# A change to a kernel

A Trainium2 kernel in raw Bass. Each change is traced through the code before it is run; then its result is given, and at the end why.

## The inputs

From the reference program:

~~~python
kernel_name = 'mk_seq_preln_d1_jaxref_r8_125f78'
~~~

The reference program's inputs, by name, type and shape:

~~~text
L0_attn_x: float32 [1, 2048, 128]
L0_attn_W_qkv: float32 [128, 3072]
L0_attn_b_qkv: float32 [3072]
L0_attn_W_out: float32 [1024, 128]
L0_attn_b_out: float32 [128]
L0_ffn_Wq: float32 [128, 128]
L0_ffn_bq: float32 [128]
L0_ffn_Wk: float32 [128, 128]
L0_ffn_bk: float32 [128]
L0_ffn_Wv: float32 [128, 128]
L0_ffn_bv: float32 [128]
L0_ffn_Wo: float32 [128, 128]
L0_ffn_bo: float32 [128]
L0_ffn_router_w: float32 [128, 1]
L0_ffn_router_b: float32 [1]
L0_ffn_W1: float32 [4, 128, 512]
L0_ffn_b1: float32 [4, 512]
L0_ffn_W2: float32 [4, 512, 128]
L0_ffn_b2: float32 [4, 128]
L0_ffn_ln1_g: float32 [128]
L0_ffn_ln1_b: float32 [128]
L0_ffn_ln2_g: float32 [128]
L0_ffn_ln2_b: float32 [128]
~~~

## The kernel

This version passes the check below. Parts that the changes do not touch are left out, as marked.

~~~python
from contextlib import ExitStack
import numpy as np
import concourse.bass as bass
from concourse import mybir
F32 = mybir.dt.float32
F32R = mybir.dt.float32r
I32 = mybir.dt.int32
ACT = mybir.ActivationFunctionType
ALU = mybir.AluOpType
AX = mybir.AxisListType
S = 2048
DM = 128
NT = S // 128
CW = 512
NC = S // CW
QT = CW // 128
EPS = 1e-5
H1, D1 = 16, 64
PAIRS = H1 // 2
STEPS1 = NT // 2
SCALE1 = D1 ** -0.5
H2, D2 = 16, 8
GROUPS = H2 // 4
STEPS2 = NT
SCALE2 = D2 ** -0.5
VW = 16
MROW = 3 * D2
E, FF = 4, 512
FT = FF // 128
LOADS1, LOADS3 = 6, 2 + 6 + E + 1
RING = 3
MAX1_STEPS = 6
EARLY1 = 4 * (STEPS1 - MAX1_STEPS)
TILES1 = [(h, q, k) for h in range(2) for q in range(QT) for k in range(NC)]
def side_items1(c):
    steps = [[] for _ in range(STEPS1)]
    for n, t in enumerate(TILES1[EARLY1:]):
        steps[n // 4].append(("max", *t))
    for n, t in enumerate(TILES1[:EARLY1]):
        steps[MAX1_STEPS + n // 4].append(("early", *t))
    for step, at, it in ((0, 1, ("acc7", 0)), (0, 3, ("acc7", 1)), (1, 1, ("accs", 0)), (1, 3, ("accs", 1)),
                         (3, 2, ("sums",)), (4, 3, ("y", 0)), (5, 3, ("y", 1))):
        steps[step].insert(at, it)
    steps[2].insert(2, ("Q",))
    for step, it in {0: [(4, ("K", 0)), (6, ("K", 1))], 1: [(4, ("K", 2)), (6, ("K", 3))],
                     2: [(3 + v, ("V", v)) for v in range(4)], 3: []}[c]:
        steps[step].append(it)
    steps[MAX1_STEPS].insert(0, ("mred",))
    steps[MAX1_STEPS].insert(2, ("fin",))
    steps[STEPS1 - 1].insert(2, ("acc6", 0))
    steps[STEPS1 - 1].append(("acc6", 1))
    return steps
END1 = [("acc7", 0), ("acc7", 1), ("accs", 0), ("accs", 1), ("sums",), ("y", 0), ("y", 1)]
DVE_ONLY = ("mred", "acc6", "acc7", "accs")
MAX2_STEPS = 13
EARLY2 = 4 * (STEPS2 - MAX2_STEPS)
TILES2 = [(h, q, k) for h in range(4) for q in range(QT) for k in range(NC)]
def side_items2(c, first):
    steps = [[] for _ in range(STEPS2)]
    for n, t in enumerate(TILES2[EARLY2:]):
        steps[n // 4].append(("max", *t))
    for n, t in enumerate(TILES2[:EARLY2]):
        steps[MAX2_STEPS + n // 4].append(("early", *t))
    steps[MAX2_STEPS].insert(0, ("mred",))
    steps[MAX2_STEPS].insert(3, ("fin",))
    if not first:
        steps[1].append(("o",))
    steps[3].append(("Q",))
    for step, it in {0: [(6, ("K", 0)), (10, ("K", 1))], 1: [(6, ("K", 2)), (10, ("K", 3))], 2: [(6, ("V",))], 3: []}[c]:
        steps[step].append(it)
    return steps
def on_pe(items):
    return [x for x in items if x[0] not in DVE_ONLY]
def uses_of(side_items, body, end=()):
    at, n = {}, 0
    for k in range(2 * NC):
        for items in side_items(k):
            for it in on_pe(items):
                at[(k, *it)] = n
                n += 1
    for it in on_pe(end):
        at[("end", *it)] = n
        n += 1
    assert n == body, (n, body)
    return at
def share(items, n):
    return [items[len(items) * k // n:len(items) * (k + 1) // n] for k in range(n)]
def build(nc, x, w_pairs, wout_pairs, bqk_pairs, bv_pairs, b_out, pos, w_groups, bqk_groups, bv_groups,
          coefs, w_o, b_o, router_w, router_b, w1, b1, w2, b2, ln1_g, ln1_b, ln2_g, ln2_b, identity, out):
    ctx = ExitStack()
    with ctx:
        def sb(name, shape, dt=F32):
            return ctx.enter_context(nc.sbuf_tensor(name, shape, dt))
        def sem(name):
            return ctx.enter_context(nc.semaphore(name))
        ka = sb("ka", [128, 2, 2, S], F32R)
        kb = sb("kb", [128, 2, 2, S], F32R)
        qa = sb("qa", [128, NC, 2, CW], F32R)
        qb = sb("qb", [128, NC, 2, CW], F32R)
        k4 = ka[:, :, 0, :]
        q4 = kb[:].rearrange("p a h n -> p (a h n)").rearrange("p (c h n) -> p c h n", c=NC, h=4)
        v1 = sb("v1", [128, 2, NT, 128])
        v1_flat = v1[:].rearrange("p a t n -> p (a t n)")
        v2_flat = v1_flat[:, 0:2 * NT * 4 * VW]
        v2 = v2_flat.rearrange("p (a t h n) -> p a t h n", a=2, t=NT, h=4)
        w1_sb = v1_flat[:, NT * 128:2 * NT * 128].rearrange("p (e n) -> p e n", e=E)
        prob = sb("prob", [128, 2, 4, 2, CW])
        accp = sb("accp", [128, 2, 2, CW])
        o2 = accp[:].rearrange("p a b n -> p (a b n)").rearrange("p (t n) -> p t n", t=NT)
        accs = sb("accs", [128, 2, CW])
        oraw = sb("oraw", [128, 2, CW])
# ... lines 112 to 114 left out
        pos_sb = sb("pos_sb", [128, S])
        s_sb = pos_sb[:].rearrange("p (t n) -> p t n", t=NT)
        x1 = sb("x1", [128, NT, DM])
        xnt = sb("xnt", [128, S])
        w_sb = sb("w_sb", [128, 2, 384])
        wout_sb = sb("wout_sb", [128, 2, DM])
        bqk_sb = sb("bqk_sb", [128, 2, 2])
        bv_sb = sb("bv_sb", [128, 2, 128])
# ... lines 123 to 125 left out
        zero = sb("zero", [128, 1])
        row_sb = sb("row_sb", [128, DM])
        mxp = sb("mxp", [128, 16, NC])
        mxp1 = [mxp[:, 0:8], mxp[:, 8:16]]
        mxp2 = [mxp, accs[:, 1, 0:16 * NC].rearrange("p (a b) -> p a b", a=16)]
        mx = sb("mx", [128, 16])
        m_rows = sb("m_rows", [16, 128], F32R)
        rs = sb("rs", [128, 16])
        stats = sb("stats", [128, NT, 6])
        credit = stats[:].rearrange("p t n -> p (t n)")
        mv = sb("mv", [128, NT, 2])
        std = sb("std", [128, NT])
        rstd = sb("rstd", [128, NT])
        prob_flat = prob[:].rearrange("p a r k n -> p (a r k n)")
        w2_sb = prob_flat[:, 0:2048].rearrange("p (e f n) -> p e f n", e=E, f=FT)
        hid = prob_flat[:, 2048:6144].rearrange("p (a f n) -> p a f n", a=2, f=FT)
        ff = prob_flat[:, 6144:8192].rearrange("p (t n) -> p t n", t=NT)
        xn_tok = prob_flat[:, 0:2048].rearrange("p (t n) -> p t n", t=NT)
        ot = v1_flat[:, 0:S]
        xt = xnt
        tail_rows = sb("tail_rows", [128, 6 + E, DM])
        b1_sb = sb("b1_sb", [128, E * FT])
        rb_sb = sb("rb_sb", [128, 1])
        wo_sb = sb("wo_sb", [128, DM])
        keys = sb("keys", [128, 4, NT])
        keys_i = sb("keys_i", [128, NT], I32)
        mask = sb("mask", [128, E, NT])
        sc = [ctx.enter_context(nc.psum_tensor(f"scores{h}", [128, 2, CW], F32)) for h in range(2)]
        acc_o = ctx.enter_context(nc.psum_tensor("acc_o", [128, CW], F32))
        ring = [ctx.enter_context(nc.psum_tensor(f"ring{n}", [128, CW], F32)) for n in range(RING)]
# ... lines 156 to 168 left out
        accs_done = [sem(f"accs_done{h}") for h in range(2)]
        mx_ready, m_dma = sem("mx_ready"), sem("m_dma")
        q_hi, q_dma = sem("q_hi"), sem("q_dma")
        kh_ready, k_ready, k_dma = sem("kh_ready"), sem("k_ready"), sem("k_dma")
        init2 = sem("init2")
        w2_dma = sem("w2_dma")
# ... lines 175 to 182 left out
        out_ready, out_dma = sem("out_ready"), sem("out_dma")
        blank = sem("blank")
        from_one = [*exp_done, *exp2_done, o2_copied, *pool_acc, *acc6_done, y_used, y_full]
        PRO1 = NC + 2 + NC + NC + 8 * NC + 1 + EARLY1
        BODY1 = 2 * (NC * (8 * NC + 1 + 1 + 3) + 8)
        PRO2 = NC + 2 + NC + 1 + 16 * NC + 1 + EARLY2
        BODY2 = 2 * (NC * (16 * NC + 1 + 1 + 1) + 5)
        assert BODY1 % RING == 0 and BODY2 % RING == 0
        START1 = 0
        LOOP1 = START1 + PRO1
        ENDS1 = LOOP1 + BODY1 * (PAIRS // 2)
        START2 = ENDS1 + 3
        LOOP2 = START2 + PRO2
        START3 = LOOP2 + BODY2 * (GROUPS // 2)
        at1 = uses_of(lambda k: side_items1(k % NC), BODY1)
        at2 = uses_of(lambda k: side_items2(k % NC, k == 0), BODY2, [("o",)])
        def served1(i, k, *item):
            return LOOP1 + BODY1 * i + at1[(k, *item)] + 1
        def served2(i, k, *item):
            return LOOP2 + BODY2 * i + at2[(k, *item)] + 1
        def side_bank(static_use):
            return ring[static_use % RING]
        block = ctx.enter_context(nc.Block())
        @block.tensor
        def _(pe):
            use = [0, 0]
            def side(first=False):
                n = use[0] + use[1]
                bank = side_bank(use[1] + use[2])
                if not (isinstance(n, int) and n < RING):
                    pe.wait_ge(side_free, n - RING + 1)
                use[1] += 1
                return bank
            use.append(0)
            def rebase(base, static):
                use[0], use[1], use[2] = base, 0, static
            def transposes(norm, src):
                pe.wait_ge(tokens_ready, norm)
                for c in range(NC):
                    bank = side()
                    for q in range(QT):
                        last = nc.tensor.transpose(bank[:, q * 128:(q + 1) * 128], src[:, c * QT + q, :], ident[:])
                    last.then_inc(side_full, 1)
            def proj(par, col, src_lo):
                bank = side()
                nc.tensor.matmul(bank[:], w_sb[:, par, col * 128:(col + 1) * 128], xnt[:, src_lo:src_lo + CW],
                                 start=True, stop=True).then_inc(side_full, 1)
            def proj_v1(par, v):
                bank = side()
                for q in range(QT):
                    t = v * QT + q
                    last = nc.tensor.matmul(bank[:, q * 128:(q + 1) * 128], xnt[:, t * 128:(t + 1) * 128],
                                            w_sb[:, par, 256:384], start=True, stop=True)
                last.then_inc(side_full, 1)
            def proj_v2(par):
                bank = side()
                for t in range(NT):
                    last = nc.tensor.matmul(bank[:, t * 32:(t + 1) * 32], xnt[:, t * 128:(t + 1) * 128],
                                            w_sb[:, par, 256:288], start=True, stop=True)
                last.then_inc(side_full, 1)
            def max_tile1(par, c, h, q, k):
                bank = side()
                nc.tensor.matmul(bank[:], qa[:, c, h, q * 128:(q + 1) * 128], ka[:, par, h, k * CW:(k + 1) * CW],
                                 start=True, stop=True).then_inc(side_full, 1)
            def max_tile2(par, c, h, q, k):
                bank = side()
                nc.tensor.matmul(bank[:], q4[:, c, h, q * 128:(q + 1) * 128], k4[:, par, k * CW:(k + 1) * CW],
                                 start=True, stop=True).then_inc(side_full, 1)
            def fin(ready, count, n):
                bank = side()
                pe.wait_ge(ready, count)
                nc.tensor.transpose(bank[0:n, 0:128], mx[:, 0:n], ident[:]).then_inc(side_full, 1)
            rebase(START1, START1 % RING)
            pe.wait_ge(ld, 16 * LOADS1)
            transposes(1, xn_tok)
            pe.wait_ge(w_dma, 48)
            pe.wait_ge(side_free, START1 + NC)
            proj(0, 0, 0)
            proj(0, 0, CW)
            for c in range(NC):
                proj(0, 1, c * CW)
            for v in range(4):
                proj_v1(0, v)
            pe.wait_ge(q_dma, 96)
            pe.wait_ge(k_dma, 96 * NC)
            for t in TILES1:
                max_tile1(0, 0, *t)
            pe.wait_ge(q_dma, 192)
            for n, t in enumerate(TILES1[:EARLY1]):
                if n == 1:
                    fin(mx_ready, 1, 8)
                max_tile1(0, 1, *t)
            def scores1(G, par, c, h, j):
                pe.wait_ge(exp_done[h], 1 + STEPS1 * G + j)
                for k in range(2):
                    t = 2 * j + k
                    keys_of = slice(t * 128, (t + 1) * 128)
                    nc.tensor.matmul(sc[h][:, k, :], ka[:, par, h, keys_of], qa[:, c, h, :], start=True, stop=False)
                    last = nc.tensor.matmul(sc[h][:, k, :], kb[0:D1 + 1, par, h, keys_of], qb[0:D1 + 1, c, h, :],
                                            start=False, stop=True)
                last.then_inc(sc_ready[h], 1)
            def values1(G, par, j, k):
                t = 2 * j + k
                for h in range(2):
                    last = nc.tensor.matmul(acc_o[64 * h:64 * h + 64, :], v1[:, par, t, 64 * h:64 * h + 64],
                                            prob[:, h, j % 4, k, :], start=(t == 0), stop=(t == NT - 1))
                return last
            def sums1(ended):
                bank = side()
                for h in range(2):
                    pe.wait_ge(accs_done[h], 1 + ended)
                    for q in range(QT):
                        last = nc.tensor.matmul(bank[:, h * QT + q:h * QT + q + 1], accs[:, h, q * 128:(q + 1) * 128],
                                                ones[:], start=True, stop=True)
                last.then_inc(side_full, 1)
            def y1(ended, pairs_begun, par, k, h):
                bank = side()
                if h == 0:
                    pe.wait_ge(wout_dma, 16 * (pairs_begun + 1))
                    pe.wait_ge(o_copied, 1 + ended)
                for q in range(QT):
                    last = nc.tensor.matmul(bank[:, q * 128:(q + 1) * 128],
                                            oraw[64 * h:64 * h + 64, k % 2, q * 128:(q + 1) * 128],
                                            wout_sb[64 * h:64 * h + 64, par, :], start=True, stop=True)
                last.then_inc(side_full, 1)
            def item1(it, p, par, c, k, G):
                kind = it[0]
                if kind == "max":
                    max_tile1(par if c < 3 else 1 - par, (c + 1) % NC, *it[1:])
                elif kind == "early":
                    max_tile1(par if c < 2 else 1 - par, (c + 2) % NC, *it[1:])
                elif kind == "fin":
                    fin(mx_ready, G + 2, 8)
                elif kind == "Q":
                    proj(par if c < 2 else 1 - par, 0, ((c + 2) % NC) * CW)
                elif kind == "K":
                    if it[1] == 0:
                        pe.wait_ge(w_dma, 48 * (p + 2))
                    proj(1 - par, 1, it[1] * CW)
                elif kind == "V":
                    proj_v1(1 - par, it[1])
                elif kind == "sums":
                    sums1(G)
                elif kind == "y":
                    y1(G, *((p + 1, par) if c else (p, 1 - par)), k - 1, it[1])
            pe.wait_ge(m_dma, 32)
            scores1(0, 0, 0, 0, 0)
            scores1(0, 0, 0, 1, 0)
            with pe.Fori(0, PAIRS // 2) as i:
                rebase(LOOP1 + BODY1 * i, LOOP1 % RING)
                for k in range(2 * NC):
                    par, c = k // NC, k % NC
                    p = 2 * i + par
                    G = NC * p + c
                    for j, items in enumerate(side_items1(c)):
                        parts = share(on_pe(items), 3)
                        nxt = (G, par, c, j + 1) if j < STEPS1 - 1 else (G + 1, (k + 1) // NC % 2, (k + 1) % NC, 0)
                        if j == STEPS1 - 1:
                            pe.wait_ge(m_dma, 32 * (G + 2))
                        scores1(nxt[0], nxt[1], nxt[2], 0, nxt[3])
                        if j == MAX1_STEPS:
                            pe.wait_ge(q_dma, 96 * (G + 3))
                            if c == 2:
                                pe.wait_ge(k_dma, 96 * NC * (p + 2))
                        for it in parts[0]:
                            item1(it, p, par, c, k, G)
# ... lines 349 to 366 left out
            pe.wait_ge(w2_dma, 48)
            proj(0, 0, 0)
            proj(0, 0, CW)
            for c in range(NC):
                proj(0, 1, c * CW)
            proj_v2(0)
            pe.wait_ge(q2_dma, 64)
# ... lines 374 to 376 left out
            pe.wait_ge(q2_dma, 128)
            for n, t in enumerate(TILES2[:EARLY2]):
                if n == 2:
                    fin(mx2_ready, 1, 16)
                max_tile2(0, 1, *t)
            def scores2(G, par, c, u, t):
                pe.wait_ge(exp2_done[u], 1 + STEPS2 * G + t)
                for k in range(2):
                    last = nc.tensor.matmul(sc[u][:, k, :], k4[:, par, t * 128:(t + 1) * 128], q4[:, c, 2 * u + k, :],
                                            start=True, stop=True)
                last.then_inc(sc2_ready[u], 1)
            def values2(par, t, u):
                for k in range(2):
                    h = 2 * u + k
                    last = nc.tensor.matmul(acc_o[32 * h:32 * h + VW, :], v2[:, par, t, h, :],
                                            prob[:, u, t % 4, k, :], start=(t == 0), stop=(t == NT - 1))
                return last
            def o_rows(G, k):
                bank = side()
                pe.wait_ge(o2_copied, 1 + G + 1)
                for q in range(QT):
                    last = nc.tensor.transpose(bank[:, q * 128:(q + 1) * 128], oraw[:, k % 2, q * 128:(q + 1) * 128],
                                               ident[:])
                last.then_inc(side_full, 1)
# ... lines 401 to 418 left out
            def early_ready(g, c, G):
                pe.wait_ge(q2_dma, 64 * (G + 3))
                if c == 2:
                    pe.wait_ge(k2_ready, NC * (g + 2))
            with pe.Fori(0, GROUPS // 2) as i:
                rebase(LOOP2 + BODY2 * i, LOOP2 % RING)
                for k in range(2 * NC):
                    par, c = k // NC, k % NC
                    g = 2 * i + par
                    G = NC * g + c
# ... lines 429 to 480 left out
            def hidden(c, e):
                n = E * c + e
                for f in range(FT):
                    pe.wait_ge(hid_ready, FT * n + f + 1)
                    nc.tensor.matmul(sc[f % 2][:, f // 2, :], w1_sb[:, e, f * 128:(f + 1) * 128],
                                     xnt[:, bass.ds(CW * c, CW)], start=True, stop=True).then_inc(h_full, 1)
            def expert_out(c, e):
                n = E * c + e
                pe.wait_ge(y_used, 1 + n)
                pe.wait_ge(hid_ready, FT * (n + 2))
                for q in range(QT):
                    for f in range(FT):
                        last = nc.tensor.matmul(acc_o[:, q * 128:(q + 1) * 128],
                                                hid[:, e % 2, f, q * 128:(q + 1) * 128], w2_sb[:, e, f, :],
                                                start=(f == 0), stop=(f == FT - 1))
                last.then_inc(y_full, 1)
# ... lines 497 to 503 left out
        def _(act):
            def deviation(n):
                act.wait_ge(var_ready, n)
                nc.scalar.activation(std[:], std[:], ACT.Sqrt).then_inc(std_ready, 1)
            deviation(1)
            def exps1(G, h, j):
                act.wait_ge(sc_ready[h], STEPS1 * G + j + 1)
                act.wait_ge(pv_done, STEPS1 * G + j + 1)
                if j < 2:
                    act.wait_ge(pool_acc[h], 1 + 5 * G)
                elif j < 4:
                    act.wait_ge((acc6_done if j == 2 else acc7_done)[h], 1 + G)
                else:
                    act.wait_ge(pool_acc[h], 1 + 5 * G + max(j - 4, 1))
                nc.scalar.activation(prob[:, h, j % 4, :, :], sc[h][:, :, :], ACT.Exp, scale=SCALE1).then_inc(exp_done[h], 1)
            def copy_o1(i, ended, k):
                act.wait_ge(pv_done, STEPS1 * ended + 4)
                act.wait_ge(side_free, served1(i, k - 1, "y", 1) if k > 0 else LOOP1 + BODY1 * i)
                nc.scalar.activation(oraw[:, k % 2, :], acc_o[:], ACT.Copy).then_inc(o_copied, 1)
            with act.Fori(0, PAIRS // 2) as i:
                for k in range(2 * NC):
                    G = NC * 2 * i + k
# ... lines 526 to 531 left out
            def exps2(G, u, t):
                act.wait_ge(sc2_ready[u], STEPS2 * G + t + 1)
                act.wait_ge(pv2_done, STEPS2 * G + t + 1)
                nc.scalar.activation(prob[:, u, t % 4, :, :], sc[u][:, :, :], ACT.Exp, scale=SCALE2).then_inc(exp2_done[u], 1)
            def copy_o2(i, G, k):
                act.wait_ge(pv2_done, STEPS2 * (G + 1) + 4)
                act.wait_ge(side_free, LOOP2 + BODY2 * i if k < 2 else served2(i, k - 1, "o"))
                nc.scalar.activation(oraw[:, k % 2, :], acc_o[:], ACT.Copy).then_inc(o2_copied, 1)
            deviation(2)
            with act.Fori(0, GROUPS // 2) as i:
                for k in range(2 * NC):
                    G = NC * 2 * i + k
# ... lines 544 to 557 left out
                        act.wait_ge(y_full, 1 + n - 1)
                    for f in range(FT):
                        act.wait_ge(h_full, FT * n + f + 1)
                        nc.scalar.activation(hid[:, e % 2, f, :], sc[f % 2][:, f // 2, :], ACT.Relu,
                                             bias=b1_sb[:, e * FT + f:e * FT + f + 1]).then_inc(hid_ready, 1)
            deviation(4)
        @block.gpsimd
        def _(pool):
            def split_keys(n, served):
                pool.wait_ge(side_free, served)
                if not (isinstance(n, int) and n == 0):
                    pool.wait_ge(k_dma, 96 * n)
                nc.gpsimd.tensor_tensor(stage_k[:, 0, :], stage_kf[:], zero[:].to_broadcast([128, CW]), ALU.subtract).then_inc(kh_ready, 1)
                pool.wait_ge(kh_ready, n + 1)
                nc.gpsimd.tensor_tensor(stage_k[:, 1, :], stage_kf[:], stage_k[:, 0, :].bitcast(F32),
                                        ALU.subtract).then_inc(k_ready, 1)
            nc.gpsimd.memset(prob[:, :, 3], 1.0).then_inc(blank, 1)
            nc.gpsimd.memset(accp[:], 1.0).then_inc(blank, 1)
            for n in range(NC):
                split_keys(n, START1 + NC + 2 + n + 1)
            def add1(G, h, j):
                pool.wait_ge(exp_done[h], 1 + STEPS1 * G + j + 1)
                if j == 1:
                    pool.wait_ge(accs_done[h], 1 + G)
                    nc.gpsimd.tensor_tensor(accp[:, h], prob[:, h, 0], prob[:, h, 1], ALU.add).then_inc(pool_acc[h], 1)
                else:
                    pool.wait_ge(pool_acc[h], 1 + 5 * G + j - 1)
                    nc.gpsimd.tensor_tensor(accp[:, h], accp[:, h], prob[:, h, j % 4], ALU.add).then_inc(pool_acc[h], 1)
            with pool.Fori(0, PAIRS // 2) as i:
                for k in range(2 * NC):
                    p, c = 2 * i + k // NC, k % NC
                    G = NC * 2 * i + k
                    for j in range(1, 6):
                        add1(G, 0, j)
                        add1(G, 1, j)
                        if c < 2 and j >= 4:
                            b = 2 * c + j - 4
                            split_keys(NC * (p + 1) + b, served1(i, k, "K", b))
            pool.wait_ge(side_free, START2)
            pool.wait_ge(m_dma, 32 * (NC * PAIRS + 1))
            pool.wait_ge(q_dma, 96 * (NC * PAIRS + 2))
            pool.wait_ge(k_dma, 96 * NC * (PAIRS + 1))
            nc.gpsimd.memset(kb[:].rearrange("p a h n -> p (a h n)").bitcast(F32), 0.0).then_inc(init2, 1)
            nc.gpsimd.memset(v2_flat, 0.0).then_inc(init2, 1)
            pool.wait_ge(init2, 2)
            nc.gpsimd.memset(v2_flat.rearrange("p (x n) -> p x n", n=VW)[:, :, D2:D2 + 1], 1.0).then_inc(init2, 1)
        @block.sync
        def _(sp):
            x_t = x.rearrange("(t p) n -> p t n", p=128)
            sp.dma_start(x1[:], x_t).then_inc(ld, 16)
            sp.dma_start(ident[:], identity).then_inc(ld, 16)
            def load_pair(p, par, first=False):
                sp.dma_start(w_sb[:, par, :], w_pairs[bass.ds(p, 1), :, :].rearrange("a k n -> (a k) n")).then_inc(w_dma, 16)
                sp.dma_start(bqk_sb[:, par, :], bqk_pairs[bass.ds(p, 1), :, :].rearrange("a k n -> (a k) n")).then_inc(w_dma, 16)
                sp.dma_start(bv_sb[:, par, :], bv_pairs[bass.ds(p, 1), :].to_broadcast([128, 128])).then_inc(w_dma, 16)
            def load_wout(p, par):
                sp.dma_start(wout_sb[:, par, :], wout_pairs[bass.ds(p, 1), :, :].rearrange("a k n -> (a k) n")).then_inc(wout_dma, 16)
            load_pair(0, 0)
            sp.dma_start(pos_sb[:], pos).then_inc(ld, 16)
            sp.dma_start(row_sb[:], b_out[None, :].to_broadcast([128, DM])).then_inc(ld, 16)
            sp.dma_start(coef_sb[:], coefs).then_inc(ld, 16)
            sp.dma_start(b1_sb[:], b1).then_inc(ld, 16)
# ... lines 620 to 623 left out
            load_wout(0, 0)
            def move_q(c, served):
                sp.wait_ge(side_free, served)
                for h in range(2):
                    half = slice(64 * h, 64 * h + 64)
                    for to in range(2):
                        sp.dma_start(qa[64 * to:64 * to + 64, c, h, :].bitcast(F32), stage_q[half, 0, :].bitcast(F32)).then_inc(q_dma, 16)
                    sp.dma_start(qb[0:64, c, h, :].bitcast(F32), stage_q[half, 1, :].bitcast(F32)).then_inc(q_dma, 16)
            def move_k(n, par, c):
                sp.wait_ge(k_ready, n + 1)
                cols = slice(c * CW, (c + 1) * CW)
                for h in range(2):
                    half = slice(64 * h, 64 * h + 64)
                    sp.dma_start(ka[0:64, par, h, cols].bitcast(F32), stage_k[half, 0, :].bitcast(F32)).then_inc(k_dma, 16)
                    sp.dma_start(ka[64:128, par, h, cols].bitcast(F32), stage_k[half, 1, :].bitcast(F32)).then_inc(k_dma, 16)
                    sp.dma_start(kb[0:64, par, h, cols].bitcast(F32), stage_k[half, 0, :].bitcast(F32)).then_inc(k_dma, 16)
            def move_m(c, served):
                sp.wait_ge(side_free, served)
                for h in range(2):
                    sp.dma_start(qb[D1:D1 + 1, c, h, :].bitcast(F32), m_rows[QT * h:QT * (h + 1), :].bitcast(F32)).then_inc(m_dma, 16)
            move_q(0, START1 + NC + 1)
            move_q(1, START1 + NC + 2)
            for c in range(NC):
                move_k(c, 0, c)
            move_m(0, START1 + PRO1 - (EARLY1 - 1))
            with sp.Fori(0, PAIRS // 2) as i:
                for k in range(2 * NC):
                    par, c = k // NC, k % NC
                    p = 2 * i + par
                    G = NC * p + c
                    move_q((c + 2) % NC, served1(i, k, "Q"))
                    if c < 2:
                        move_k(NC * (p + 1) + 2 * c, 1 - par, 2 * c)
                    if c == 2:
                        load_pair(p + 2, par)
                        sp.wait_ge(side_free, served1(i, k - 1, "fin"))
                        load_wout(p + 1, 1 - par)
                    move_m((c + 1) % NC, served1(i, k, "fin"))
                    if c < 2:
                        move_k(NC * (p + 1) + 2 * c + 1, 1 - par, 2 * c + 1)
            def load_group(g, par):
                sp.dma_start(w_sb[:, par, 0:288], w_groups[bass.ds(g, 1), :, :].rearrange("a k n -> (a k) n")).then_inc(w2_dma, 16)
                sp.dma_start(bqk_sb[:, par, :], bqk_groups[bass.ds(g, 1), :, :].rearrange("a k n -> (a k) n")).then_inc(w2_dma, 16)
                sp.dma_start(bv_sb[:, par, 0:32], bv_groups[bass.ds(g, 1), :].to_broadcast([128, 32])).then_inc(w2_dma, 16)
            sp.wait_ge(side_free, START2)
            sp.wait_ge(w_dma, 48 * (PAIRS + 2))
# ... lines 670 to 674 left out
            sp.dma_start(wo_sb[:], w_o).then_inc(ld3, 16)
            for n, src in enumerate((b_o, ln1_g, ln1_b, ln2_g, ln2_b, router_w)):
                sp.dma_start(tail_rows[:, n, :], src[None, :].to_broadcast([128, DM])).then_inc(ld3, 16)
            for e in range(E):
                sp.dma_start(tail_rows[:, 6 + e, :], b2[e:e + 1, :].to_broadcast([128, DM])).then_inc(ld3, 16)
            sp.dma_start(rb_sb[:], router_b[None, :].to_broadcast([128, 1])).then_inc(ld3, 16)
            def move_q2(n, c):
                sp.wait_ge(q2_ready, n + 1)
                for h in range(4):
                    rows = slice(32 * h, 32 * h + 32)
                    sp.dma_start(q4[rows, c, h, :].bitcast(F32), stage_q[rows, 0, :].bitcast(F32)).then_inc(q2_dma, 16)
            def move_m2(c, served):
                sp.wait_ge(side_free, served)
                for h in range(4):
                    sp.dma_start(q4[32 * h + MROW:32 * h + MROW + 1, c, h, :].bitcast(F32), m_rows[QT * h:QT * (h + 1), :].bitcast(F32)).then_inc(m2_dma, 16)
# ... lines 690 to 693 left out
            with sp.Fori(0, GROUPS // 2) as i:
                for k in range(2 * NC):
                    par, c = k // NC, k % NC
                    g = 2 * i + par
                    G = NC * g + c
                    move_q2(G + 2, (c + 2) % NC)
                    if c == 2:
                        load_group(g + 2, par)
                    move_m2((c + 1) % NC, served2(i, k, "fin"))
            sp.wait_ge(side_free, START3)
            sp.wait_ge(m2_dma, 64 * (NC * GROUPS + 1))
# ... lines 705 to 714 left out
        def _(dve):
            use = [0, 0, 0]
            own = [0]
            def link(ins):
                own[0] += 1
                ins.then_inc(dve_own, 1)
                dve.wait_ge(dve_own, own[0])
            def rebase(base, static):
                use[0], use[1], use[2] = base, 0, static
            def side():
                bank = side_bank(use[1] + use[2])
                use[1] += 1
                dve.wait_ge(side_full, use[0] + use[1])
                return bank
            def norm(n, dst, src, affine=None):
                for t in range(NT):
                    last = nc.vector.bn_stats(stats[:, t, :], src[:, t, :])
                link(last)
                for t in range(NT):
                    last = nc.vector.bn_aggr(mv[:, t, :], stats[:, t, :])
                link(last)
                nc.vector.tensor_scalar(std[:], mv[:, :, 1], EPS, None, ALU.add).then_inc(var_ready, 1)
                dve.wait_ge(std_ready, n)
                link(nc.vector.reciprocal(rstd[:], std[:]))
                for t in range(NT):
                    last = nc.vector.tensor_scalar(dst[:, t, :], src[:, t, :], mv[:, t, 0:1], rstd[:, t:t + 1],
                                                   ALU.subtract, ALU.mult)
                if affine is not None:
                    link(last)
                    link(nc.vector.tensor_tensor(dst[:], dst[:], all_tokens(affine[0]), ALU.mult))
                    last = nc.vector.tensor_tensor(dst[:], dst[:], all_tokens(affine[1]), ALU.add)
                return last
            def all_tokens(row):
                return tail_rows[:, row:row + 1, :].to_broadcast([128, NT, DM])
            def copy_transposed(dst):
                for c in range(NC):
                    bank = side()
                    nc.vector.tensor_copy(dst[:, c * CW:(c + 1) * CW], bank[:]).then_inc(side_free, 1)
            for par in range(2):
                for h in range(2):
                    last = nc.vector.memset(kb[D1:D1 + 1, par, h, :].bitcast(F32), 1.0)
            link(last)
            link(nc.vector.memset(ones[:], 1.0))
            link(nc.vector.memset(zero[:], 0.0))
            nc.vector.memset(credit[:, 0:1], 0.0).then_inc(pv_done, 4)
            nc.vector.memset(credit[:, 1:2], 0.0).then_inc(pv2_done, 4)
            nc.vector.memset(credit[:, 2:3], 0.0).then_inc(hid_ready, FT)
            for n, s in enumerate(from_one):
                nc.vector.memset(credit[:, 3 + n:4 + n], 0.0).then_inc(s, 1)
            link(nc.vector.memset(credit[:, 40:41], 0.0))
            dve.wait_ge(ld, 16 * LOADS1)
            rebase(START1, START1 % RING)
            norm(1, xn_tok, x1).then_inc(tokens_ready, 1)
            copy_transposed(xnt)
            link(nc.vector.tensor_tensor(x1[:], x1[:], row_sb[:].rearrange("p (a n) -> p a n", a=1)
                                         .to_broadcast([128, NT, DM]), ALU.add))
            def done_so_far():
                dve.wait_ge(side_free, use[0] + use[1])
            def q_proj(n, par):
                if not (isinstance(n, int) and n == 0):
                    dve.wait_ge(q_dma, 96 * n)
                bank = side()
                bias = bqk_sb[:, par, 0:1]
                nc.vector.tensor_scalar(stage_q[:, 0, :], bank[:], bias, None, ALU.add).then_inc(q_hi, 1)
                dve.wait_ge(q_hi, n + 1)
                nc.vector.scalar_tensor_tensor(stage_q[:, 1, :], bank[:], bias, stage_q[:, 0, :].bitcast(F32),
                                               ALU.add, ALU.subtract).then_inc(side_free, 1)
            def k_proj(n, par, c):
                if not (isinstance(n, int) and n == 0):
                    dve.wait_ge(k_ready, n)
                bank = side()
                nc.vector.scalar_tensor_tensor(stage_kf[:], bank[:], bqk_sb[:, par, 1:2], pos_sb[:, c * CW:(c + 1) * CW],
                                               ALU.add, ALU.add).then_inc(side_free, 1)
            def v_proj(par, v):
                bank = side()
                nc.vector.tensor_tensor(v1[:, par, v * QT:(v + 1) * QT, :], bank[:].rearrange("p (t n) -> p t n", t=QT),
                                        bv_sb[:, par:par + 1, :].to_broadcast([128, QT, 128]), ALU.add).then_inc(side_free, 1)
            def max_tile(h, q, k, partial):
                bank = side()
                nc.vector.reduce_max(partial[:, h * QT + q, k:k + 1], bank[:], AX.X).then_inc(side_free, 1)
            def mred(heads, ready, partial):
                done_so_far()
                nc.vector.reduce_max(mx[:, 0:heads * QT], partial[:, 0:heads * QT, :], AX.X).then_inc(ready, 1)
            def fin(n, heads, moved):
                if not (isinstance(n, int) and n == 0):
                    dve.wait_ge(moved, 16 * heads * n)
                bank = side()
                nc.vector.tensor_scalar(m_rows[0:heads * QT, :], bank[0:heads * QT, 0:128], -1.0, None,
                                        ALU.mult).then_inc(side_free, 1)
            link(nc.vector.memset(acc_o[:], 0.0))
            dve.wait_ge(blank, 2)
            dve.wait_ge(w_dma, 48)
            q_proj(0, 0)
            q_proj(1, 0)
            for c in range(NC):
                k_proj(c, 0, c)
            for v in range(4):
                v_proj(0, v)
            for t in TILES1:
                max_tile(*t, mxp1[0])
            mred(2, mx_ready, mxp1[0])
            for n, t in enumerate(TILES1[:EARLY1]):
                if n == 1:
                    fin(0, 2, m_dma)
                max_tile(*t, mxp1[1])
            def add_last(h, j, done):
                nc.vector.tensor_tensor(accp[:, h], accp[:, h], prob[:, h, j % 4], ALU.add).then_inc(done[h], 1)
            def item1(it, p, par, c, k, G):
                kind = it[0]
                last_k = k - 1
                if kind == "max":
                    max_tile(*it[1:], mxp1[(k + 1) % 2])
                elif kind == "early":
                    max_tile(*it[1:], mxp1[k % 2])
                elif kind == "mred":
                    mred(2, mx_ready, mxp1[(k + 1) % 2])
                elif kind == "fin":
                    fin(G + 1, 2, m_dma)
                elif kind == "Q":
                    q_proj(G + 2, par if c < 2 else 1 - par)
                elif kind == "K":
                    if it[1] == 0:
                        dve.wait_ge(w_dma, 48 * (p + 2))
                    k_proj(NC * (p + 1) + it[1], 1 - par, it[1])
                elif kind == "V":
                    v_proj(1 - par, it[1])
                elif kind == "acc6":
                    h = it[1]
                    dve.wait_ge(exp_done[h], 1 + STEPS1 * G + 7)
                    dve.wait_ge(pool_acc[h], 1 + 5 * (G + 1))
                    add_last(h, 6, acc6_done)
                else:
                    end1(it, G, (c - 1) % NC)
            def end1(it, ended, c):
# ... lines 849 to 854 left out
                elif kind == "accs":
                    h = it[1]
                    dve.wait_ge(acc7_done[h], 1 + ended)
                    nc.vector.tensor_tensor(accs[:, h, :], accp[:, h, 0, :], accp[:, h, 1, :], ALU.add).then_inc(accs_done[h], 1)
                elif kind == "sums":
                    bank = side()
                    nc.vector.reciprocal(rs[:, 0:2 * QT], bank[:, 0:2 * QT]).then_inc(side_free, 1)
                elif kind == "y":
# ... lines 863 to 865 left out
                    for q in range(QT):
                        t = c * QT + q
                        last = nc.vector.scalar_tensor_tensor(x1[:, t, :], bank[:, q * 128:(q + 1) * 128],
                                                              rs[:, h * QT + q:h * QT + q + 1], x1[:, t, :],
                                                              ALU.mult, ALU.add)
                    last.then_inc(side_free, 1)
            with dve.Fori(0, PAIRS // 2) as i:
                rebase(LOOP1 + BODY1 * i, LOOP1 % RING)
                for k in range(2 * NC):
                    par, c = k // NC, k % NC
                    p = 2 * i + par
                    G = NC * p + c
# ... lines 878 to 884 left out
            dve.wait_ge(side_free, START2)
            norm(2, s_sb, x1).then_inc(tokens_ready, 1)
            copy_transposed(xnt)
            dve.wait_ge(w2_dma, 48)
            def parts2(bank, bias, col, hi, mixed, part, part_count):
                nc.vector.tensor_scalar(hi, bank[:], bias, None, ALU.add).then_inc(part, 1)
                nc.vector.tensor_scalar(mixed, bank[:], bias, coef_sb[:, col:col + 1], ALU.add, ALU.mult).then_inc(side_free, 1)
                dve.wait_ge(part, part_count)
                done_so_far()
            def q2_proj(n, par):
                if not (isinstance(n, int) and n == 0):
                    dve.wait_ge(q2_ready, n)
                bank = side()
                parts2(bank, bqk_sb[:, par, 0:1], 0, stage_q[:, 1, :], accs[:, 0, :], q2_part, n + 1)
                if not (isinstance(n, int) and n == 0):
                    dve.wait_ge(q2_dma, 64 * n)
                nc.vector.scalar_tensor_tensor(stage_q[:, 0, :], stage_q[:, 1, :].bitcast(F32), coef_sb[:, 1:2],
                                               accs[:, 0, :], ALU.mult, ALU.add).then_inc(q2_ready, 1)
            def k2_proj(n, par, c):
                if not (isinstance(n, int) and n == 0):
                    dve.wait_ge(k2_ready, n)
                bank = side()
                parts2(bank, bqk_sb[:, par, 1:2], 2, stage_k[:, 0, :], stage_kf[:], k2_part, n + 1)
                nc.vector.scalar_tensor_tensor(k4[:, par, c * CW:(c + 1) * CW], stage_k[:, 0, :].bitcast(F32),
                                               coef_sb[:, 3:4], stage_kf[:], ALU.mult, ALU.add).then_inc(k2_ready, 1)
            def v2_proj(par):
                bank = side()
                nc.vector.tensor_tensor(v2[:, par, :, :, 0:D2], bank[:].rearrange("p (t h n) -> p t h n", t=NT, h=4),
                                        bv_sb[:, par, 0:32].rearrange("p (a h n) -> p a h n", a=1, h=4)
                                        .to_broadcast([128, NT, 4, D2]), ALU.add).then_inc(side_free, 1)
            q2_proj(0, 0)
            q2_proj(1, 0)
# ... lines 917 to 920 left out
            for t in TILES2:
                max_tile(*t, mxp2[0])
            mred(4, mx2_ready, mxp2[0])
            for n, t in enumerate(TILES2[:EARLY2]):
                if n == 2:
                    fin(0, 4, m2_dma)
                max_tile(*t, mxp2[1])
            def o_rows(G, g, c):
                bank = side()
                rows = bank[:].rearrange("p (t h r) -> p t h r", t=QT, h=4)
                nc.vector.reciprocal(rs[:].rearrange("p (t h a) -> p t h a", t=QT, h=4), rows[:, :, :, D2:D2 + 1]).then_inc(rs2_ready, 1)
                dve.wait_ge(rs2_ready, G + 1)
                nc.vector.tensor_tensor(o2[:, c * QT:(c + 1) * QT, bass.ds(32 * g, 32)].rearrange("p t (h n) -> p t h n", h=4),
                                        rows[:, :, :, 0:D2],
                                        rs[:].rearrange("p (t h a) -> p t h a", t=QT, h=4).to_broadcast([128, QT, 4, D2]),
                                        ALU.mult).then_inc(side_free, 1)
            with dve.Fori(0, GROUPS // 2) as i:
                rebase(LOOP2 + BODY2 * i, LOOP2 % RING)
                for k in range(2 * NC):
                    par, c = k // NC, k % NC
                    g = 2 * i + par
                    G = NC * g + c
# ... lines 943 to 968 left out
            for c in range(NC):
                bank = side()
                tiles = slice(c * QT, (c + 1) * QT)
                nc.vector.tensor_tensor(s_sb[:, tiles, :], s_sb[:, tiles, :], bank[:].rearrange("p (t n) -> p t n", t=QT),
                                        ALU.add).then_inc(side_free, 1)
            done_so_far()
            link(nc.vector.tensor_tensor(s_sb[:], s_sb[:], all_tokens(0), ALU.add))
# ... lines 976 to 981 left out
            def floor(dst, src, tmp):
                link(nc.vector.tensor_copy(keys_i[:], src))
                link(nc.vector.tensor_copy(dst, keys_i[:]))
                link(nc.vector.tensor_tensor(tmp, dst, src, ALU.is_gt))
                link(nc.vector.tensor_tensor(dst, dst, tmp, ALU.subtract))
# ... lines 987 to 1011 left out
            for c in range(NC):
                tiles = slice(c * QT, (c + 1) * QT)
                nc.vector.tensor_tensor(ff[:, tiles, :], ff[:, tiles, :], x1[:, tiles, :], ALU.add).then_inc(out_ready, 1)
def positions():
    f = np.float32
    freq = np.exp((np.arange(0, D1, 2, dtype=f) * f(-(np.log(10000.0) / D1))).astype(np.float64)).astype(f)
    angle = np.arange(S, dtype=f)[:, None] * freq
    pe = np.zeros((S, D1), f)
    pe[:, 0::2] = np.sin(angle.astype(np.float64))
    pe[:, 1::2] = np.cos(angle.astype(np.float64))
    return np.ascontiguousarray(np.tile(pe.T, (2, 1)))
def coefficients():
    out = np.zeros((128, 4), np.float32)
    for h in range(4):
        r = 32 * h
        out[r:r + 2 * D2, 1] = 1
        out[r + 2 * D2:r + 3 * D2, 0], out[r + 2 * D2:r + 3 * D2, 1] = 1, -1
        out[r:r + D2, 3] = 1
        out[r + D2:r + 2 * D2, 2], out[r + D2:r + 2 * D2, 3] = 1, -1
        out[r + 2 * D2:r + MROW + 1, 3] = 1
    return out
def kernel(**inputs):
# ... lines 1034 to 1047 left out
    def thrice(cols, one):
        c = cols.reshape(-1, GROUPS, 4, D2)
        rows = np.zeros((c.shape[0], GROUPS, 4, 32), f)
        for n in range(3):
            rows[..., n * D2:(n + 1) * D2] = c
        rows[..., MROW] = one
        return rows.reshape(-1, GROUPS, 128)
# ... lines 1055 to 1068 left out
    handles = {k: nc.dram_tensor(k, v.shape, mybir.dt.from_np(v.dtype), kind="ExternalInput").ap() for k, v in arrays.items()}
    out = nc.dram_tensor("out", [S, DM], F32, kind="ExternalOutput").ap()
# ... lines 1071 to 1074 left out
~~~

## The check

Each version is built for the chip and then run in the instruction-level simulator with its race detector on. The run must end, and the outputs must be finite and agree with the reference within bounds. A version can fail by a data race, a semaphore race, a deadlock, NaN or inf, wrong values, a read of memory that it has not written, or a refusal by the build. The simulator fills memory that was never written with NaN and refuses most reads of bytes that still belong to an earlier tile. The race detector takes semaphore waits and drains, with what follows from them, as order. Queue order serves between TensorE's matmuls and transposes, except in the row-tile case below; on another engine it does not order a compute instruction's write after an earlier compute instruction's read, whatever the distance. It also counts as data races, when nothing orders them, two engines on one PSUM bank and 32-partition quadrant, reads included; two matmuls from different row tiles of one tiling mode into one bank and quadrant; and two Pool instructions in which different Q7 cores both read or both write the same 16 partitions, the cores being counted from each operand's start partition. A wait on an engine's compute instruction covers its earlier compute instructions. Most reads of SBUF or PSUM bytes last written under another tensor's name are refused, padding included.

## Change 1, to the kernel above

~~~diff
--- before.py
+++ after.py
@@ -50,6 +50,11 @@
     steps[STEPS1 - 1].insert(2, ("acc6", 0))
     steps[STEPS1 - 1].append(("acc6", 1))
     return steps
+def start_items1():
+    tiles = [[("max", h, q, k) for h in range(2) for q in range(QT)] for k in range(NC)]
+    early = [("early", *t) for t in TILES1[:EARLY1]]
+    return ([("Q", 0), ("K", 0), ("V", 0), ("V", 1), ("K", 1), ("Q", 1), ("V", 2), ("V", 3)] + tiles[0] + [("K", 2)] + tiles[1]
+            + [("K", 3)] + tiles[2] + tiles[3] + [("mred",), early[0], ("fin",)] + early[1:])
 END1 = [("acc7", 0), ("acc7", 1), ("accs", 0), ("accs", 1), ("sums",), ("y", 0), ("y", 1)]
 DVE_ONLY = ("mred", "acc6", "acc7", "accs")
 MAX2_STEPS = 13
@@ -200,6 +205,8 @@
             return LOOP1 + BODY1 * i + at1[(k, *item)] + 1
         def served2(i, k, *item):
             return LOOP2 + BODY2 * i + at2[(k, *item)] + 1
+        def start1(*item):
+            return START1 + NC + on_pe(start_items1()).index(item) + 1
         def side_bank(static_use):
             return ring[static_use % RING]
         block = ctx.enter_context(nc.Block())
@@ -257,21 +264,24 @@
             transposes(1, xn_tok)
             pe.wait_ge(w_dma, 48)
             pe.wait_ge(side_free, START1 + NC)
-            proj(0, 0, 0)
-            proj(0, 0, CW)
-            for c in range(NC):
-                proj(0, 1, c * CW)
-            for v in range(4):
-                proj_v1(0, v)
-            pe.wait_ge(q_dma, 96)
-            pe.wait_ge(k_dma, 96 * NC)
-            for t in TILES1:
-                max_tile1(0, 0, *t)
-            pe.wait_ge(q_dma, 192)
-            for n, t in enumerate(TILES1[:EARLY1]):
-                if n == 1:
+            for it in on_pe(start_items1()):
+                kind = it[0]
+                if kind == "Q":
+                    proj(0, 0, it[1] * CW)
+                elif kind == "K":
+                    proj(0, 1, it[1] * CW)
+                elif kind == "V":
+                    proj_v1(0, it[1])
+                elif kind == "max":
+                    if it[1:3] == (0, 0):
+                        pe.wait_ge(q_dma, 96)
+                        pe.wait_ge(k_dma, 96 * (it[3] + 1))
+                    max_tile1(0, 0, *it[1:])
+                elif kind == "early":
+                    pe.wait_ge(q_dma, 192)
+                    max_tile1(0, 1, *it[1:])
+                else:
                     fin(mx_ready, 1, 8)
-                max_tile1(0, 1, *t)
             def scores1(G, par, c, h, j):
                 pe.wait_ge(exp_done[h], 1 + STEPS1 * G + j)
                 for k in range(2):
@@ -573,8 +583,12 @@
                                         ALU.subtract).then_inc(k_ready, 1)
             nc.gpsimd.memset(prob[:, :, 3], 1.0).then_inc(blank, 1)
             nc.gpsimd.memset(accp[:], 1.0).then_inc(blank, 1)
+            for par in range(2):
+                for h in range(2):
+                    pool.wait_ge(blank, 2 + 2 * par + h)
+                    nc.gpsimd.memset(kb[D1:D1 + 1, par, h, :].bitcast(F32), 1.0).then_inc(blank, 1)
             for n in range(NC):
-                split_keys(n, START1 + NC + 2 + n + 1)
+                split_keys(n, start1("K", n))
             def add1(G, h, j):
                 pool.wait_ge(exp_done[h], 1 + STEPS1 * G + j + 1)
                 if j == 1:
@@ -641,11 +655,12 @@
                 sp.wait_ge(side_free, served)
                 for h in range(2):
                     sp.dma_start(qb[D1:D1 + 1, c, h, :].bitcast(F32), m_rows[QT * h:QT * (h + 1), :].bitcast(F32)).then_inc(m_dma, 16)
-            move_q(0, START1 + NC + 1)
-            move_q(1, START1 + NC + 2)
-            for c in range(NC):
+            move_q(0, start1("Q", 0))
+            move_k(0, 0, 0)
+            move_q(1, start1("Q", 1))
+            for c in range(1, NC):
                 move_k(c, 0, c)
-            move_m(0, START1 + PRO1 - (EARLY1 - 1))
+            move_m(0, start1("fin"))
             with sp.Fori(0, PAIRS // 2) as i:
                 for k in range(2 * NC):
                     par, c = k // NC, k % NC
@@ -750,10 +765,6 @@
                 for c in range(NC):
                     bank = side()
                     nc.vector.tensor_copy(dst[:, c * CW:(c + 1) * CW], bank[:]).then_inc(side_free, 1)
-            for par in range(2):
-                for h in range(2):
-                    last = nc.vector.memset(kb[D1:D1 + 1, par, h, :].bitcast(F32), 1.0)
-            link(last)
             link(nc.vector.memset(ones[:], 1.0))
             link(nc.vector.memset(zero[:], 0.0))
             nc.vector.memset(credit[:, 0:1], 0.0).then_inc(pv_done, 4)
@@ -766,8 +777,6 @@
             rebase(START1, START1 % RING)
             norm(1, xn_tok, x1).then_inc(tokens_ready, 1)
             copy_transposed(xnt)
-            link(nc.vector.tensor_tensor(x1[:], x1[:], row_sb[:].rearrange("p (a n) -> p a n", a=1)
-                                         .to_broadcast([128, NT, DM]), ALU.add))
             def done_so_far():
                 dve.wait_ge(side_free, use[0] + use[1])
             def q_proj(n, par):
@@ -802,21 +811,25 @@
                 nc.vector.tensor_scalar(m_rows[0:heads * QT, :], bank[0:heads * QT, 0:128], -1.0, None,
                                         ALU.mult).then_inc(side_free, 1)
             link(nc.vector.memset(acc_o[:], 0.0))
-            dve.wait_ge(blank, 2)
+            dve.wait_ge(blank, 6)
             dve.wait_ge(w_dma, 48)
-            q_proj(0, 0)
-            q_proj(1, 0)
-            for c in range(NC):
-                k_proj(c, 0, c)
-            for v in range(4):
-                v_proj(0, v)
-            for t in TILES1:
-                max_tile(*t, mxp1[0])
-            mred(2, mx_ready, mxp1[0])
-            for n, t in enumerate(TILES1[:EARLY1]):
-                if n == 1:
+            for it in start_items1():
+                kind = it[0]
+                if kind == "Q":
+                    q_proj(it[1], 0)
+                elif kind == "K":
+                    k_proj(it[1], 0, it[1])
+                elif kind == "V":
+                    v_proj(0, it[1])
+                elif kind == "mred":
+                    mred(2, mx_ready, mxp1[0])
+                elif kind == "fin":
                     fin(0, 2, m_dma)
-                max_tile(*t, mxp1[1])
+                else:
+                    max_tile(*it[1:], mxp1[kind == "early"])
+                if it == ("V", 3):
+                    link(nc.vector.tensor_tensor(x1[:], x1[:], row_sb[:].rearrange("p (a n) -> p a n", a=1)
+                                                 .to_broadcast([128, NT, DM]), ALU.add))
             def add_last(h, j, done):
                 nc.vector.tensor_tensor(accp[:, h], accp[:, h], prob[:, h, j % 4], ALU.add).then_inc(done[h], 1)
             def item1(it, p, par, c, k, G):
~~~

### Trace

1. Hunks in order.
   - `start_items1` is a new list of prologue work: projections, "max" tiles, `mred`, early tiles, `fin`.
   - `start1(*item)` turns a list place into a `side_free` count.
   - PE prologue: it follows the list, and waits on `q_dma` and `k_dma` per key chunk; it touches ring banks, `qa`, `ka`, `xnt`.
   - Pool: four memsets of `kb[D1:D1+1, par, h, :]`, chained on `blank`; `split_keys` gets new served counts.
   - SP: `move_k(0, 0, 0)` goes before `move_q(1, ...)`; `move_m(0, ...)` gets its count from `start1`.
   - DVE: the kb memsets and their `link` go; the x1 += row_sb add moves to after ("V", 3); `blank` is awaited at 6; the prologue follows the list.

2. List length. NC = 4, QT = 4, EARLY1 = 4*(8-6) = 8. The eight first items, 8 tiles, K2, 8 tiles, K3, 16 tiles, early[0], fin and 7 early tiles make 8+8+1+8+1+16+1+1+7 = 51 on the PE. With NC = 4 transposes that is 55. PRO1 = 4+2+4+4+32+1+8 = 55. `LOOP1` and the ring phase therefore hold. Each of the 32 tiles appears once, since `tiles[k]` covers 2 heads by 4 q for each of 4 k.

3. Counts from `start1`. Q0 is index 0, giving 5. K0 is 1, giving 6. K1 is 4, giving 9. Q1 is 5, giving 10. K2 is 16, giving 21. K3 is 25, giving 30. `fin` is index 8+8+1+8+1+16+1 = 43, giving 48; the old formula 55-(8-1) also gives 48. The item tuples match, because `start1("fin")` builds `("fin",)`.

4. Do PE and DVE use banks in the same order? The PE walks `on_pe(start_items1())`, which drops only `mred`. The DVE walks the full list, and `mred` calls `done_so_far()`, not `side()`. The x1 add takes no bank. Use n on both sides is ring[n % 3], and the PE waits `side_free >= n - 2` before reuse. Same order, closed.

5. Does the first trip of the interleaving deadlock? DVE: `q_proj(0, 0)` has no `q_dma` wait and makes side_free 5; `k_proj(0, 0, 0)` makes 6; V0 and V1 make 8. SP's `move_q(0, 5)` issues six DMAs, giving q_dma 96. Pool's `split_keys(0, 6)` writes stage_k and sets k_ready 1. SP then issues `move_k(0,0,0)`, giving k_dma 96. DVE's K1 waits `k_ready >= 1`, which Pool supplies with no need of K1; side_free becomes 9. Q1 waits `q_dma >= 96`, from `move_q(0)`; side_free becomes 10. SP's `move_q(1, 10)` passes. V2 and V3 bring 12.
   The PE cannot block on K1 or Q1 beyond bank reuse, which the DVE frees in order.

6. Middle and last trips. `("max",0,0,0)` waits q_dma 96 and k_dma 96; both come from step 5. After 8 tiles side_free is 20. K2 on the DVE waits k_ready 2; `split_keys(1, 9)` waits k_dma 96, both met. `("max",0,0,1)` waits k_dma 192, from `move_k(1)`, which needs k_ready 2 and stands after `move_q(1)`. K3 waits k_ready 3; `split_keys(2, 21)` waits k_dma 192. Tiles k = 2 wait 288, from `move_k(2)`. Tiles k = 3 wait 384, from `move_k(3)` after `split_keys(3, 30)`, whose K3 was served before tiles[2]. Each wait points to something issued earlier in every queue. No cycle.

7. Does any tile read ka before its chunk has landed? The wait stands at `it[1:3] == (0, 0)`, the first element of each `tiles[k]`, because h and q start at 0. The other seven follow in PE order. Early tiles read all four chunks of par 0, after 384, and qa chunk 1 under `pe.wait_ge(q_dma, 192)`. Closed.

8. Could a later DMA's increments satisfy an earlier count? The Trainium skill warns that two in-flight DMAs on one semaphore can fill each other's count. `move_k(1)` needs k_ready 2, which needs split 1, which waited for k_dma 96; so no increment of chunk n+1 starts before chunk n's 96 is complete. `move_q(1)` needs side_free 10, which the DVE reaches only after `dve.wait_ge(q_dma, 96)`. The counts stay unambiguous.

9. Staging overwrite. `stage_kf`: k_proj(n) waits k_ready n, after both Pool reads of the previous chunk. `stage_k`: split n waits k_dma 96n, so the DMA reads are done. `stage_q`: q_proj(1) waits q_dma 96. The waits sit inside the functions and moved with the items.

10. Pool kb memsets: legal? The memset is into SBUF, one partition at 64, through the same `.bitcast(F32)` view that the DVE used; Pool is barred from PSUM. The prob and accp memsets start at partition 0, so core 4 writes partitions 64-79; the kb memset starts at 64, so core 0 writes there. The Trainium skill says successive Pool instructions do not order the Q7 cores. The waits are 2, 3, 4, 5 for (par,h) = (0,0), (0,1), (1,0), (1,1). The first covers both big memsets and each next covers its predecessor; the final value is 6.
    Next comes `split_keys(0, 6)`, writing stage_k from partition 0. Is it ordered after the fourth kb memset? Pool does not wait for blank 6 itself. It waits `side_free >= 6`, though, and the DVE reaches 5 and 6 only after `dve.wait_ge(blank, 6)`. The order follows.

11. Who sees row D1 of kb? `scores1` reads `kb[0:D1 + 1, ...]` after `m_dma` 32, from `move_m(0, 48)`, which waits on DVE increments made after blank 6. The k DMAs write `kb[0:64]`, not partition 64. Pool's later whole-kb memset waits START2. Written under the name kb and ordered.

12. Removed DVE `link(last)`: `own` counts links as they are written, so the later `dve_own` targets shift with it. `ones` and `zero` keep their own links. The printed lines show no other engine waiting on `dve_own`.

13. Moved x1 add. Its in-place write must follow norm's reads of x1. Norm's last instruction raises `tokens_ready`, the PE waits for it before transposing, and the DVE's `side()` waits on side_full for those transposes; so norm's reads are complete. Row_sb landed under `ld`. The add's `link` finishes it before any `y` item updates x1 in the loop. The new place is later, and between the old place and the new one no x1 consumer appears among the printed lines.

14. Maxima. `mxp1[kind == "early"]` indexes 0 or 1. Tiles of chunk 0 fill all of mxp1[0], 8 rows by 4 k, before `mred`, whose `done_so_far()` covers the 32 reductions. PE `fin` waits mx_ready 1, raised before early[0] and fin on the DVE. DVE `fin` writes m_rows and raises side_free to 48, SP's count. Closed.

15. V projections read `xnt` after `side_free >= 4` and `w_sb` after `w_dma` 48; they write v1 before its first read in the loop. Nothing else printed writes v1 there.

16. Weighing: no fault was found. The riskiest access is the single-partition Pool memset at partition 64 beside full-width Pool writes; it is closed by the `blank` chain and by `dve.wait_ge(blank, 6)` ahead of `side_free` 6. The second risk, the interleaved K and max items, is closed by `pe.wait_ge(k_dma, 96 * (it[3] + 1))`. The forecast is that the version passes.

Verdict before the run: it passes the check (chance of passing: 90 in 100).

### Result

The version passed the check.

## Why change 1 passed

A near version failed with a data race:

~~~text
RaceCondition: Serialization hazard (Pool instruction with Q7 core 4 writing SBUF partitions 64-79 then Pool instruction with Q7 core 0 writing SBUF partitions 64-79): the earlier instruction is Pool instruction #6 and engine Pool is only synchronized with Pool instructions through #4 when the current instruction issues; two Q7 cores both reading, or both writing, the same 16 SBUF partitions at the same time can corrupt data and hang the Pool engine (seen on trn2 hardware). Make the Pool engine wait for the earlier instruction's completion before it issues the current one.
Earlier instruction:
[cut]
~~~

From that version to this one:

~~~diff
--- before.py
+++ after.py
@@ -586,4 +586,5 @@
             for par in range(2):
                 for h in range(2):
+                    pool.wait_ge(blank, 2 + 2 * par + h)
                     nc.gpsimd.memset(kb[D1:D1 + 1, par, h, :].bitcast(F32), 1.0).then_inc(blank, 1)
             for n in range(NC):
~~~

The riskiest place is the new Pool memset of `kb[D1:D1 + 1, par, h, :]`. `D1` is 64, so the operand starts at partition 64 and core 0 writes it. The two memsets before it, of `prob[:, :, 3]` and `accp[:]`, start at partition 0, so there core 4 writes partitions 64-79.

The rule is that two Q7 cores both writing the same 16 partitions need a wait or an explicit drain between the instructions. It comes from the check and the message. The Trainium skill's GPSIMD page adds that consecutive Pool instructions are not a barrier between cores.

The line that keeps it right is `pool.wait_ge(blank, 2 + 2 * par + h)`. Its first value, 2, covers both big memsets; the later values, 3, 4 and 5, each cover the preceding kb memset.

The near version lacks only that line. Its message reports core 4 writing partitions 64-79, then core 0 writing them. Among the printed Pool instructions, only a kb memset starts at 64. The earlier instruction is cut off; it is likely the `accp` memset, with `prob` the other candidate.

On the far side, `split_keys(0, ...)` writes `stage_k` from partition 0. It waits for `side_free` 6, which the DVE reaches only after `dve.wait_ge(blank, 6)`.

The trace in hindsight. Step 10 decided it: it named core 4 against core 0 on partitions 64-79, the wait values 2 to 5, and the order into `split_keys` through `dve.wait_ge(blank, 6)`. The near version's message confirms that hazard.

The recounts hold: 51 items plus 4 transposes give 55, which equals PRO1; the `start1` counts are 5, 6, 9, 10, 21, 30 and 48. 

The pass settles, in the simulator, the deadlock and DMA-count doubts of steps 5, 6 and 8. Steps 12 and 15 rest on the printed lines alone, as they say. Chip behaviour is not run.

To carry over. When a Pool write starting at a nonzero partition is placed next to Pool writes starting at partition 0, count the Q7 cores from each operand's start and look for a completion wait or an explicit drain on both sides of the new write.
